# Per-pair staging of the conditioned matrices moved from GpSimd to the Scalar engine, with the offset rows and the register-load helper reorganised

A Trainium2 kernel in raw Bass, reviewed for correctness before it was run.

## The reference

~~~python
import numpy as np
import jax
import jax.numpy as jnp
def _softmax(x, axis=-1):
    return jax.nn.softmax(x, axis=axis)
def _gelu(x):
    return jax.nn.gelu(x, approximate=True)
def _silu(x):
    return jax.nn.silu(x)
def _sigmoid(x):
    return jax.nn.sigmoid(x)
def _layernorm(x, axis=-1, eps=1e-05):
    m = jnp.mean(x, axis=axis, keepdims=True)
    v = jnp.var(x, axis=axis, keepdims=True)
    return (x - m) / jnp.sqrt(v + eps)
def _scatter_add(tgt, idx, src, axis=0):
    return tgt.at[idx].add(src)
def _segment_sum(src, seg, n):
    return jax.ops.segment_sum(src, seg, n)
kernel_name = 'mk_cond_resid_d2_seqx_r4_6943b0'
def setup_inputs(seed: int=0):
    np.random.seed(seed)
    _w = jnp.asarray
    def _rec_inputs():
        import jax
        import jax.numpy as jnp
        _rk = jax.random.key(seed)
        x = -7.109e-05 + 0.9999 * jax.random.normal(jax.random.fold_in(_rk, 1), (128, 64, 1024), jnp.float32)
        _lenS = 64 - jax.random.randint(jax.random.fold_in(_rk, 7), (128,), 0, max(1, 64 // 4) + 1, jnp.int32)
        _lenS2 = 64 - jax.random.randint(jax.random.fold_in(_rk, 8), (128,), 0, max(1, 64 // 4) + 1, jnp.int32)
        itok_B_0_15 = jax.random.randint(jax.random.fold_in(_rk, 11), (128,), 0, 16, jnp.int32)
        itok_B_4_50 = jax.random.randint(jax.random.fold_in(_rk, 12), (128,), 4, 51, jnp.int32)
        return (x, itok_B_0_15, itok_B_4_50)
    x, itok_B_0_15, itok_B_4_50 = _rec_inputs()
    def _L0_cond_setup():
        import jax, jax.numpy as jnp
        import numpy as np
        NUM_CONDITIONS = 16
        IN_CH = 64
        OUT_CH = 64
        B = 64
        T = 1024
        key = jax.random.key(seed)
        k_x, k_w, k_c = jax.random.split(key, 3)
        x = jax.random.normal(k_x, (B, IN_CH, T), dtype=jnp.float32)
        bound = float(np.sqrt(6.0 / IN_CH))
        weights = jax.random.uniform(k_w, (NUM_CONDITIONS, IN_CH, OUT_CH), dtype=jnp.float32, minval=-bound, maxval=bound)
        condition = jax.random.randint(k_c, (B,), 0, NUM_CONDITIONS, dtype=jnp.int64)
        return {'x': x, 'weights': weights, 'condition': condition}
    _L0_cond_all = _L0_cond_setup()
    _L0_cond_in = {k: v for k, v in _L0_cond_all.items() if k in ('weights',)}
    del _L0_cond_all
    def _L1_cond_setup():
        import jax, jax.numpy as jnp
        import numpy as np
        RANK = 16
        ALPHA = 16.0
        SCALING = ALPHA / RANK
        key = jax.random.key(seed)
        k1, k2, k3, k4 = jax.random.split(key, 4)
        batch, n_tok, d_in, d_out, n_adapters, rank = (8, 512, 1024, 1024, 64, RANK)
        x = jax.random.normal(k1, (batch, n_tok, d_in), dtype=jnp.float32)
        A = jax.random.normal(k2, (n_adapters, d_out, rank), dtype=jnp.float32) * 0.02
        B = jax.random.normal(k3, (n_adapters, rank, d_in), dtype=jnp.float32)
        adapter_ids = jax.random.randint(k4, (batch,), 0, n_adapters, dtype=jnp.int32)
        return {'x': x, 'A': A, 'B': B, 'adapter_ids': adapter_ids}
    _L1_cond_all = _L1_cond_setup()
    _L1_cond_in = {k: v for k, v in _L1_cond_all.items() if k in ('A', 'B')}
    del _L1_cond_all
    return {'x': x, 'itok_B_0_15': itok_B_0_15, 'itok_B_4_50': itok_B_4_50, 'L0_cond_weights': _L0_cond_in['weights'], 'L1_cond_A': _L1_cond_in['A'], 'L1_cond_B': _L1_cond_in['B']}
def reference(x, itok_B_0_15, itok_B_4_50, L0_cond_weights, L1_cond_A, L1_cond_B):
    import jax
    import jax.numpy as jnp
    def _L0_cond_ref(x, weights, condition):
        import jax, jax.numpy as jnp
        import numpy as np
        NUM_CONDITIONS = 16
        IN_CH = 64
        OUT_CH = 64
        B = 64
        T = 1024
        W = weights[condition]
        return jnp.einsum('bct,bcd->bdt', x, W)
    def _L1_cond_ref(x, A, B, adapter_ids):
        import jax, jax.numpy as jnp
        import numpy as np
        RANK = 16
        ALPHA = 16.0
        SCALING = ALPHA / RANK
        B_req = B[adapter_ids]
        A_req = A[adapter_ids]
        Bx = jnp.einsum('bni,bri->bnr', x, B_req)
        out = jnp.einsum('bnr,bor->bno', Bx, A_req)
        return out * SCALING
    x = x + _L0_cond_ref(x, L0_cond_weights, itok_B_0_15)
    x = x + _L1_cond_ref(x, L1_cond_A, L1_cond_B, itok_B_4_50)
    return x
_drawn_inputs = setup_inputs
def setup_inputs(seed=0):
    import zlib
    import numpy as np
    out = dict(_drawn_inputs(seed))
    spreads = {}
    factors = {}
    for name, (base, spread) in spreads.items():
        noise = np.random.default_rng([zlib.crc32(name.encode()), seed]).standard_normal(out[name].shape)
        drawn = base * np.exp(spread * noise) if base else spread * noise
        out[name] = jnp.asarray(drawn.astype(out[name].dtype))
    for name, factor in factors.items():
        out[name] = (out[name] * factor).astype(out[name].dtype)
    return out
~~~

## The kernel before

This version passed the check below.

~~~python
from contextlib import ExitStack
import concourse.bass as bass
from concourse import mybir
F32 = mybir.dt.float32
I32 = mybir.dt.int32
ALU = mybir.AluOpType
AX_X = mybir.AxisListType.X
P = 128
UNROLL = 4
A_RAWS = 4
TABLE_UNROLL = 4
def wait(engine, semaphore, value):
    if not isinstance(value, int) or value > 0:
        engine.wait_ge(semaphore, value)
def cond_lora_kernel(nc, x, cond_ids, adapter_ids, cond_w, lora_a, lora_b, out):
    BATCH, C, T = x.shape
    CONDS = cond_w.shape[0]
    ADAPTERS, _, R = lora_a.shape
    PAIRS = BATCH // 2
    CHUNKS = T // P
    BANK = 512
    HALVES = T // BANK
    PER_SLAB = C // R
    SLABS = ADAPTERS // PER_SLAB
    PER_GROUP = P // R
    GROUPS = ADAPTERS // PER_GROUP
    QUADS = 4
    assert 2 * C == P and 2 * R * QUADS == P and CHUNKS == 2 * QUADS and HALVES == 2
    assert PAIRS % UNROLL == 0 and GROUPS % TABLE_UNROLL == 0 and CONDS * C == T
    a_loads = lora_a.rearrange("(g q e) (w s) r -> g q w e (s r)", q=QUADS, e=2, s=32)
    b_loads = lora_b.rearrange("(l g a) r t -> l (a r) g t", g=2, a=PER_GROUP)
    x_pairs = x.rearrange("(n a) c t -> n a c t", a=2)
    out_pairs = out.rearrange("(n a) c t -> n (a c) t", a=2)
    with ExitStack() as ctx:
        def sb(name, shape, dtype=F32):
            return ctx.enter_context(nc.sbuf_tensor(name, shape, dtype))
        def sem(name):
            return ctx.enter_context(nc.semaphore(name))
        at_table = sb("at_table", [P, SLABS, T])
        bt_table = sb("bt_table", [P, CHUNKS, ADAPTERS, R])
        m_table = sb("m_table", [P, CONDS, C])
        ident = sb("ident", [P, P])
        ident2 = sb("ident2", [P, C])
        ids = sb("ids", [1, 2, BATCH], I32)
        offsets = sb("offsets", [1, 4, BATCH], I32)
        in_slab_row = sb("in_slab_row", [1, BATCH], I32)
        slab_row = sb("slab_row", [1, BATCH], I32)
        ids_all = sb("ids_all", [P, BATCH], I32)
        in_slab = sb("in_slab", [P, BATCH], I32)
        slab_mask = sb("slab_mask", [P, PAIRS, PER_SLAB])
        a_raw = sb("a_raw", [P, A_RAWS, 2, 32 * R])
        b_raw = sb("b_raw", [P, 2, 2, T])
        moving = sb("moving", [P, UNROLL, 2, T])
        weights = sb("weights", [P, UNROLL, 2, C])
        b_pair = sb("b_pair", [P, UNROLL, CHUNKS, 2, R])
        x_t = sb("x_t", [P, 2, CHUNKS, P])
        result = sb("result", [P, UNROLL, T])
        bx_parts = sb("bx_parts", [P, P])
        bx = sb("bx", [P, R])
        bx_spread = sb("bx_spread", [P, PER_SLAB, R])
        bank = [ctx.enter_context(nc.psum_tensor(f"bank{k}", [P, BANK], F32)) for k in range(8)]
        out_bank = bank[0:4]
        xt_bank = bank[4:6]
        parts_bank = bank[6]
        spread_bank = bank[7]
        bx_cols = spread_bank[:, 0:P]
        h_cols = spread_bank[:, P : P + C]
        ids_in = sem("ids_in")
        ids_all_in = sem("ids_all_in")
        w_in = sem("w_in")
        clamped = sem("clamped")
        offsets_ready = sem("offsets_ready")
        mask_steps = sem("mask_steps")
        ident_steps = sem("ident_steps")
        ident_ready = sem("ident_ready")
        ident2_ready = sem("ident2_ready")
        m_table_ready = sem("m_table_ready")
        a_raw_in = [sem(f"a_raw_in{k}") for k in range(A_RAWS)]
        b_raw_in = [sem(f"b_raw_in{k}") for k in range(2)]
        b_turned = sem("b_turned")
        b_moved = sem("b_moved")
        a_turned = sem("a_turned")
        a_lower = sem("a_lower")
        a_upper = sem("a_upper")
        x_in = [sem(f"x_in{k}") for k in range(UNROLL)]
        stored = [sem(f"stored{k}") for k in range(UNROLL)]
        xt_done = sem("xt_done")
        xt_moved = sem("xt_moved")
        b_staged = sem("b_staged")
        m_staged = sem("m_staged")
        slab_staged = sem("slab_staged")
        parts_done = sem("parts_done")
        parts_moved = sem("parts_moved")
        bx_done = sem("bx_done")
        bx_summed = sem("bx_summed")
        spread_ready = sem("spread_ready")
        h_done = sem("h_done")
        h_moved = sem("h_moved")
        out_done = sem("out_done")
        out_moved = sem("out_moved")
        block = ctx.enter_context(nc.Block())
        def pairs(engine, step, first=0, last=0):
            turns = PAIRS // UNROLL
            for turn in range(first):
                for slot in range(UNROLL):
                    step(turn * UNROLL + slot, slot, turn)
            with engine.Fori(first, turns - last) as turn:
                for slot in range(UNROLL):
                    step(turn * UNROLL + slot, slot, turn)
            for turn in range(turns - last, turns):
                for slot in range(UNROLL):
                    step(turn * UNROLL + slot, slot, turn)
        @block.sync
        def _(sp):
            sp.dma_start(ids[:, 0, :], cond_ids.rearrange("(o n) -> o n", o=1)).then_inc(ids_in, 16)
            sp.dma_start(ids[:, 1, :], adapter_ids.rearrange("(o n) -> o n", o=1)).then_inc(ids_in, 16)
            def load_b(n):
                k = n % 2
                wait(sp, b_turned, (n - 1) * 4)
                sp.dma_start(b_raw[:, k, :, :], b_loads[n]).then_inc(b_raw_in[k], 16)
            def load_x(pair, slot, turn):
                wait(sp, out_done, (pair - UNROLL + 1) * HALVES)
                sp.dma_start(moving[0:C, slot, 0, :], x_pairs[pair, 0]).then_inc(x_in[slot], 16)
                sp.dma_start(moving[C:P, slot, 1, :], x_pairs[pair, 1]).then_inc(x_in[slot], 16)
            def store(pair, slot, turn):
                sp.wait_ge(out_moved, (pair + 1) * HALVES)
                sp.dma_start(out_pairs[pair], result[:, slot, :]).then_inc(stored[slot], 16)
            load_b(0)
            load_b(1)
            sp.dma_start(m_table[0:C, :, :], cond_w.rearrange("w c d -> c w d")).then_inc(w_in, 16)
            sp.dma_start(m_table[C:P, :, :], cond_w.rearrange("w c d -> c w d")).then_inc(w_in, 16)
            sp.dma_start(ids_all[:, :], adapter_ids.partition_broadcast(P)).then_inc(ids_all_in, 16)
            load_x(0, 0, 0)
            load_x(1, 1, 0)
            for n in range(2, GROUPS // 2):
                load_b(n)
            load_x(2, 2, 0)
            load_x(3, 3, 0)
            with sp.Fori(1, PAIRS // UNROLL) as turn:
                for slot in range(UNROLL):
                    load_x(turn * UNROLL + slot, slot, turn)
                    store((turn - 1) * UNROLL + slot, slot, turn)
            for slot in range(UNROLL):
                store(PAIRS - UNROLL + slot, slot, 0)
            for slot in range(UNROLL):
                sp.wait_ge(stored[slot], 16 * (PAIRS // UNROLL))
        @block.gpsimd
        def _(pool):
            nc.gpsimd.memset(ident[:, :], 0.0).then_inc(ident_steps, 1)
            pool.wait_ge(ident_steps, 1)
            nc.gpsimd.affine_select(
                out=ident[:, :], in_=ident[:, :], compare_op=ALU.not_equal, fill=1.0, base=0,
                pattern=[[-1, P]], channel_multiplier=1,
            ).then_inc(ident_ready, 1)
            for g in range(GROUPS):
                k = g % A_RAWS
                wait(pool, a_turned, g - A_RAWS + 1)
                for q in range(QUADS):
                    pool.dma_start(a_raw[32 * q : 32 * q + 32, k, :, :], a_loads[g, q]).then_inc(a_raw_in[k], 16)
            pool.wait_ge(offsets_ready, 3)
            pool.wait_ge(m_table_ready, 1)
            pool.wait_ge(b_moved, 2 * GROUPS)
            def place(kind, batch, last):
                return nc.values_load(
                    offsets[:, kind, bass.ds(batch, 1)], engines=[mybir.EngineType.Pool], min_val=0, max_val=last,
                    skip_runtime_bounds_check_because="the ids are clamped before offsets are worked out",
                )
            def stage(pair, slot, turn):
                a = [place(2, 2 * pair + h, (ADAPTERS - 1) * R) for h in range(2)]
                w = [place(0, 2 * pair + h, (CONDS - 1) * C) for h in range(2)]
                bt = bt_table[:, :, :, :].rearrange("p j a r -> p j (a r)")
                m = m_table[:, :, :].rearrange("p w d -> p (w d)")
                wait(pool, parts_done, pair - UNROLL + 1)
                for h in range(2):
                    nc.gpsimd.tensor_copy(b_pair[:, slot, :, h, :], bt[:, :, bass.ds(a[h], R)]).then_inc(b_staged, 1)
                wait(pool, out_done, (pair - UNROLL + 1) * HALVES)
                pool.wait_ge(b_staged, 2 * (pair + 1))
                nc.gpsimd.tensor_copy(weights[0:C, slot, 0, :], m[0:C, bass.ds(w[0], C)]).then_inc(m_staged, 1)
                pool.wait_ge(m_staged, 2 * pair + 1)
                nc.gpsimd.tensor_copy(weights[C:P, slot, 1, :], m[C:P, bass.ds(w[1], C)]).then_inc(m_staged, 1)
                pool.wait_ge(m_staged, 2 * pair + 2)
            pairs(pool, stage, first=1)
        @block.scalar
        def _(act):
            with act.Fori(0, GROUPS // TABLE_UNROLL) as turn:
                for k in range(TABLE_UNROLL):
                    g = turn * TABLE_UNROLL + k
                    for u in range(2):
                        act.wait_ge(b_turned, 2 * g + u + 1)
                        nc.scalar.copy(
                            bt_table[:, 4 * u : 4 * u + 4, :, :].rearrange("p j a r -> p j (a r)")[:, :, bass.ds(g * P, P)],
                            bank[2 * k + u][:, :].rearrange("p (j c) -> p j c", c=P),
                        ).then_inc(b_moved, 1)
                    act.wait_ge(a_turned, g + 1)
                    nc.scalar.copy(
                        at_table[C:P, bass.ds(2 * g + 1, 1), :], at_table[0:C, bass.ds(2 * g, 1), :]
                    ).then_inc(a_upper, 1)
            def move_x(pair, slot, half):
                act.wait_ge(xt_done, 2 * pair + half + 1)
                nc.scalar.copy(
                    x_t[:, slot % 2, :, half * C : half * C + C],
                    xt_bank[half][:, :].rearrange("p (j c) -> p j c", c=C),
                ).then_inc(xt_moved, 1)
            def move_out(pair, slot, half):
                act.wait_ge(out_done, HALVES * pair + half + 1)
                nc.scalar.copy(
                    result[:, slot, half * BANK : (half + 1) * BANK], out_bank[2 * (slot % 2) + half][:, :]
                ).then_inc(out_moved, 1)
            def move(pair, slot, turn):
                ahead = (slot + 2) % UNROLL
                last = isinstance(pair, int) and pair + 2 >= PAIRS
                if not last:
                    move_x(pair + 2, ahead, 0)
                if half_wait(turn):
                    act.wait_ge(stored[slot], 16 * turn)
                move_out(pair, slot, 0)
                if not last:
                    move_x(pair + 2, ahead, 1)
                move_out(pair, slot, 1)
            def half_wait(turn):
                return not isinstance(turn, int) or turn > 0
            for pair in range(2):
                for half in range(2):
                    move_x(pair, pair, half)
            pairs(act, move, first=1, last=1)
        @block.vector
        def _(dve):
            dve.wait_ge(ids_in, 32)
            nc.vector.tensor_scalar(offsets[:, 1, :], ids[:, 0, :], 0, CONDS - 1, ALU.max, ALU.min).then_inc(clamped, 1)
            nc.vector.tensor_scalar(ids[:, 1, :], ids[:, 1, :], 0, ADAPTERS - 1, ALU.max, ALU.min).then_inc(clamped, 1)
            dve.wait_ge(clamped, 2)
            nc.vector.tensor_scalar(offsets[:, 0, :], offsets[:, 1, :], C, None, ALU.mult).then_inc(offsets_ready, 1)
            nc.vector.tensor_scalar(offsets[:, 2, :], ids[:, 1, :], R, None, ALU.mult).then_inc(offsets_ready, 1)
            nc.vector.tensor_scalar(in_slab_row[:, :], ids[:, 1, :], PER_SLAB - 1, None, ALU.bitwise_and).then_inc(clamped, 1)
            dve.wait_ge(clamped, 3)
            nc.vector.tensor_tensor(slab_row[:, :], ids[:, 1, :], in_slab_row[:, :], ALU.subtract).then_inc(clamped, 1)
            dve.wait_ge(clamped, 4)
            of_even = slab_row[:, :].rearrange("o (n h) -> o h n", h=2)[:, 0]
            nc.vector.tensor_scalar(of_even, of_even, PER_SLAB, None, ALU.bitwise_xor).then_inc(clamped, 1)
            dve.wait_ge(clamped, 5)
            nc.vector.tensor_scalar(offsets[:, 3, :], slab_row[:, :], T // PER_SLAB, None, ALU.mult).then_inc(offsets_ready, 1)
            dve.wait_ge(ident_ready, 1)
            nc.vector.tensor_tensor(ident2[:, :], ident[:, 0:C], ident[:, C:P], ALU.add).then_inc(ident2_ready, 1)
            dve.wait_ge(ident2_ready, 1)
            dve.wait_ge(w_in, 32)
            nc.vector.tensor_tensor(
                m_table[:, :, :], m_table[:, :, :], ident2[:, :].unsqueeze(1).to_broadcast([P, CONDS, C]), ALU.add
            ).then_inc(m_table_ready, 1)
            dve.wait_ge(ids_all_in, 16)
            nc.vector.tensor_scalar(ids_all[:, :], ids_all[:, :], 0, ADAPTERS - 1, ALU.max, ALU.min).then_inc(mask_steps, 1)
            dve.wait_ge(mask_steps, 1)
            nc.vector.tensor_scalar(in_slab[:, :], ids_all[:, :], PER_SLAB - 1, None, ALU.bitwise_and).then_inc(mask_steps, 1)
            dve.wait_ge(mask_steps, 2)
            own = in_slab[:, :].rearrange("p (n h) -> p h n", h=2)
            for h in range(2):
                rows = slice(h * C, h * C + C)
                for k in range(PER_SLAB):
                    nc.vector.tensor_scalar(slab_mask[rows, :, k], own[rows, h, :], k, None, ALU.is_equal).then_inc(
                        mask_steps, 1
                    )
            dve.wait_ge(mask_steps, 2 + 2 * PER_SLAB)
            for g in range(GROUPS):
                dve.wait_ge(a_raw_in[g % A_RAWS], 16 * QUADS * (g // A_RAWS + 1))
                nc.vector.transpose(
                    at_table[:, 2 * g, :].rearrange("p (w s) -> p s w", s=32),
                    a_raw[:, g % A_RAWS, :, :].rearrange("p e (s r) -> p s e r", r=R),
                ).then_inc(a_turned, 1)
                dve.wait_ge(a_turned, g + 1)
                nc.vector.tensor_copy(at_table[0:C, 2 * g + 1, :], at_table[C:P, 2 * g, :]).then_inc(a_lower, 1)
            dve.wait_ge(a_lower, GROUPS)
            dve.wait_ge(a_upper, GROUPS)
            dve.wait_ge(offsets_ready, 3)
            def stage_slab(pair, slot, h):
                at = nc.values_load(
                    offsets[:, 3, bass.ds(2 * pair + h, 1)], engines=[mybir.EngineType.DVE], min_val=0,
                    max_val=(SLABS - 1) * T,
                    skip_runtime_bounds_check_because="the ids are clamped before offsets are worked out",
                )
                rows = slice(C, P) if h == 0 else slice(0, C)
                wait(dve, out_done, (pair - UNROLL + 1) * HALVES)
                nc.vector.tensor_copy(
                    moving[rows, slot, h, :], at_table[rows, :, :].rearrange("p s t -> p (s t)")[:, bass.ds(at, T)]
                ).then_inc(slab_staged, 1)
            def parts(pair):
                dve.wait_ge(parts_done, pair + 1)
                nc.vector.tensor_copy(bx_parts[:, :], parts_bank[:, 0:P]).then_inc(parts_moved, 1)
            def spread(pair):
                dve.wait_ge(bx_done, pair + 1)
                for h in range(2):
                    rows = slice(h * C, h * C + C)
                    nc.vector.tensor_reduce(
                        bx[rows, :],
                        bx_cols[rows, :].rearrange("p (q h r) -> p h r q", q=QUADS, h=2)[:, h],
                        AX_X, ALU.add,
                    ).then_inc(bx_summed, 1)
                dve.wait_ge(bx_summed, 2 * (pair + 1))
                nc.vector.tensor_tensor(
                    bx_spread[:, :, :],
                    bx[:, :].unsqueeze(1).to_broadcast([P, PER_SLAB, R]),
                    slab_mask[:, bass.ds(pair, 1), :].rearrange("p o k -> p (o k)").unsqueeze(2).to_broadcast([P, PER_SLAB, R]),
                    ALU.mult,
                ).then_inc(spread_ready, 1)
            def move_h(pair, slot):
                dve.wait_ge(h_done, pair + 1)
                nc.vector.tensor_copy(weights[C:P, slot, 0, :], h_cols[C:P, :]).then_inc(h_moved, 1)
                nc.vector.tensor_copy(weights[0:C, slot, 1, :], h_cols[0:C, :]).then_inc(h_moved, 1)
            def step(pair, slot, turn):
                ahead = (slot + 1) % UNROLL
                if isinstance(pair, int) and pair + 1 >= PAIRS:
                    return
                parts(pair + 1)
                stage_slab(pair + 1, ahead, 0)
                spread(pair + 1)
                stage_slab(pair + 1, ahead, 1)
                move_h(pair + 1, ahead)
            parts(0)
            stage_slab(0, 0, 0)
            spread(0)
            stage_slab(0, 0, 1)
            move_h(0, 0)
            pairs(dve, step, first=1, last=1)
        @block.tensor
        def _(pe):
            pe.wait_ge(ident_ready, 1)
            with pe.Fori(0, GROUPS // TABLE_UNROLL) as turn:
                for k in range(TABLE_UNROLL):
                    if k % 2 == 0:
                        pe.wait_ge(b_raw_in[k // 2], 16 * (turn + 1))
                    for u in range(2):
                        for j in range(4):
                            done = nc.tensor.transpose(
                                bank[2 * k + u][:, j * P : (j + 1) * P],
                                b_raw[:, k // 2, k % 2, (4 * u + j) * P : (4 * u + j + 1) * P],
                                ident[:, :],
                            )
                        done.then_inc(b_turned, 1)
                pe.wait_ge(b_moved, 2 * TABLE_UNROLL * (turn + 1))
            def arrived(slot, turn):
                pe.wait_ge(x_in[slot], 32 * (turn + 1))
            def transpose_x(slot, half):
                rows = slice(half * C, half * C + C)
                for j in range(CHUNKS):
                    done = nc.tensor.transpose(
                        xt_bank[half][:, j * C : (j + 1) * C],
                        moving[rows, slot, half, j * P : (j + 1) * P],
                        ident[rows, rows],
                    )
                done.then_inc(xt_done, 1)
            def project(pair, slot):
                pe.wait_ge(xt_moved, 2 * (pair + 1))
                pe.wait_ge(b_staged, 2 * (pair + 1))
                for j in range(CHUNKS):
                    q = j % QUADS
                    done = nc.tensor.matmul(
                        parts_bank[32 * q : 32 * q + 32, 0:P],
                        b_pair[:, slot, j, :, :].rearrange("p h r -> p (h r)"),
                        x_t[:, slot % 2, j, :],
                        start=j < QUADS, stop=j >= QUADS,
                    )
                done.then_inc(parts_done, 1)
            def turn_parts(pair):
                pe.wait_ge(parts_moved, pair + 1)
                nc.tensor.transpose(bx_cols, bx_parts[:, :], ident[:, :]).then_inc(bx_done, 1)
            def apply_m(pair, slot):
                pe.wait_ge(m_table_ready, 1)
                pe.wait_ge(spread_ready, pair + 1)
                pe.wait_ge(m_staged, 2 * (pair + 1))
                for h in range(2):
                    rows = slice(h * C, h * C + C)
                    to = slice(C, P) if h == 0 else slice(0, C)
                    done = nc.tensor.matmul(
                        h_cols[to, :],
                        bx_spread[rows, :, :].rearrange("p k r -> p (k r)"),
                        weights[rows, slot, h, :],
                        start=True, stop=True,
                    )
                done.then_inc(h_done, 1)
            def multiply(pair, slot, half):
                if half == 0:
                    pe.wait_ge(slab_staged, 2 * (pair + 1))
                    pe.wait_ge(h_moved, 2 * (pair + 1))
                wait(pe, out_moved, 2 * (pair - 2) + half + 1)
                for h in range(2):
                    done = nc.tensor.matmul(
                        out_bank[2 * (slot % 2) + half][h * C : h * C + C, :],
                        weights[:, slot, h, :],
                        moving[:, slot, h, half * BANK : (half + 1) * BANK],
                        start=True, stop=True,
                    )
                done.then_inc(out_done, 1)
            def step(pair, slot, turn):
                one = (slot + 1) % UNROLL
                two = (slot + 2) % UNROLL
                static = isinstance(pair, int)
                if not static or pair + 2 < PAIRS:
                    arrived(two, turn + (slot + 2) // UNROLL)
                if not static or pair + 1 < PAIRS:
                    project(pair + 1, one)
                if not static or pair + 2 < PAIRS:
                    transpose_x(two, 0)
                multiply(pair, slot, 0)
                if not static or pair + 1 < PAIRS:
                    turn_parts(pair + 1)
                if not static or pair + 2 < PAIRS:
                    transpose_x(two, 1)
                multiply(pair, slot, 1)
                if not static or pair + 1 < PAIRS:
                    apply_m(pair + 1, one)
            arrived(0, 0)
            transpose_x(0, 0)
            transpose_x(0, 1)
            arrived(1, 0)
            project(0, 0)
            transpose_x(1, 0)
            turn_parts(0)
            transpose_x(1, 1)
            apply_m(0, 0)
            pairs(pe, step, first=1, last=1)
_INS = ["x", "itok_B_0_15", "itok_B_4_50", "L0_cond_weights", "L1_cond_A", "L1_cond_B"]
def kernel(**inputs):
    import numpy as _np
    import concourse.bacc as _bacc
    from concourse import mybir as _mybir
    from concourse.bass_utils import run_bass_kernel_spmd as _run
    nc = _bacc.Bacc("TRN2", target_bir_lowering=False, num_devices=1)
    arrays, args = {}, []
    for name in _INS:
        a = _np.ascontiguousarray(inputs[name])
        arrays[f"in_{name}"] = a
        args.append(nc.dram_tensor(f"in_{name}", a.shape, _mybir.dt.from_np(a.dtype), kind="ExternalInput").ap())
    out = nc.dram_tensor("out_0", arrays["in_x"].shape, _mybir.dt.float32, kind="ExternalOutput").ap()
    cond_lora_kernel(nc, *args, out)
    r = _run(nc, [arrays], core_ids=[0])
    return r.results[0]["out_0"]
~~~

## The change

The GpSimd engine staged both the gathered B columns and the conditioned matrices for every pair, with waits on its own semaphores between the copies. The change leaves GpSimd only the B columns and lets the Scalar engine copy the two conditioned blocks two pairs ahead, in the same place where it already moves the transposed x. One shared `place` helper now loads offsets for all three engines, from three named rows `M_AT`, `B_AT` and `A_AT`. The clamped condition ids get a row of their own, `cond_row`.

~~~diff
--- before.py
+++ after.py
@@ -7,8 +7,9 @@
 AX_X = mybir.AxisListType.X
 P = 128
 UNROLL = 4
 A_RAWS = 4
+M_AT, B_AT, A_AT = range(3)
 TABLE_UNROLL = 4
 def wait(engine, semaphore, value):
     if not isinstance(value, int) or value > 0:
         engine.wait_ge(semaphore, value)
@@ -41,9 +42,10 @@
         m_table = sb("m_table", [P, CONDS, C])
         ident = sb("ident", [P, P])
         ident2 = sb("ident2", [P, C])
         ids = sb("ids", [1, 2, BATCH], I32)
-        offsets = sb("offsets", [1, 4, BATCH], I32)
+        offsets = sb("offsets", [1, 3, BATCH], I32)
+        cond_row = sb("cond_row", [1, BATCH], I32)
         in_slab_row = sb("in_slab_row", [1, BATCH], I32)
         slab_row = sb("slab_row", [1, BATCH], I32)
         ids_all = sb("ids_all", [P, BATCH], I32)
         in_slab = sb("in_slab", [P, BATCH], I32)
@@ -109,8 +111,13 @@
                     step(turn * UNROLL + slot, slot, turn)
             for turn in range(turns - last, turns):
                 for slot in range(UNROLL):
                     step(turn * UNROLL + slot, slot, turn)
+        def place(engine, kind, batch, last):
+            return nc.values_load(
+                offsets[:, kind, bass.ds(batch, 1)], engines=[engine], min_val=0, max_val=last,
+                skip_runtime_bounds_check_because="the ids are clamped before the places are worked out",
+            )
         @block.sync
         def _(sp):
             sp.dma_start(ids[:, 0, :], cond_ids.rearrange("(o n) -> o n", o=1)).then_inc(ids_in, 16)
             sp.dma_start(ids[:, 1, :], adapter_ids.rearrange("(o n) -> o n", o=1)).then_inc(ids_in, 16)
@@ -157,29 +164,17 @@
                 wait(pool, a_turned, g - A_RAWS + 1)
                 for q in range(QUADS):
                     pool.dma_start(a_raw[32 * q : 32 * q + 32, k, :, :], a_loads[g, q]).then_inc(a_raw_in[k], 16)
             pool.wait_ge(offsets_ready, 3)
-            pool.wait_ge(m_table_ready, 1)
             pool.wait_ge(b_moved, 2 * GROUPS)
-            def place(kind, batch, last):
-                return nc.values_load(
-                    offsets[:, kind, bass.ds(batch, 1)], engines=[mybir.EngineType.Pool], min_val=0, max_val=last,
-                    skip_runtime_bounds_check_because="the ids are clamped before offsets are worked out",
-                )
             def stage(pair, slot, turn):
-                a = [place(2, 2 * pair + h, (ADAPTERS - 1) * R) for h in range(2)]
-                w = [place(0, 2 * pair + h, (CONDS - 1) * C) for h in range(2)]
-                bt = bt_table[:, :, :, :].rearrange("p j a r -> p j (a r)")
-                m = m_table[:, :, :].rearrange("p w d -> p (w d)")
+                at = [place(mybir.EngineType.Pool, B_AT, 2 * pair + h, (ADAPTERS - 1) * R) for h in range(2)]
                 wait(pool, parts_done, pair - UNROLL + 1)
                 for h in range(2):
-                    nc.gpsimd.tensor_copy(b_pair[:, slot, :, h, :], bt[:, :, bass.ds(a[h], R)]).then_inc(b_staged, 1)
-                wait(pool, out_done, (pair - UNROLL + 1) * HALVES)
-                pool.wait_ge(b_staged, 2 * (pair + 1))
-                nc.gpsimd.tensor_copy(weights[0:C, slot, 0, :], m[0:C, bass.ds(w[0], C)]).then_inc(m_staged, 1)
-                pool.wait_ge(m_staged, 2 * pair + 1)
-                nc.gpsimd.tensor_copy(weights[C:P, slot, 1, :], m[C:P, bass.ds(w[1], C)]).then_inc(m_staged, 1)
-                pool.wait_ge(m_staged, 2 * pair + 2)
+                    nc.gpsimd.tensor_copy(
+                        b_pair[:, slot, :, h, :],
+                        bt_table[:, :, :, :].rearrange("p j a r -> p j (a r)")[:, :, bass.ds(at[h], R)],
+                    ).then_inc(b_staged, 1)
             pairs(pool, stage, first=1)
         @block.scalar
         def _(act):
             with act.Fori(0, GROUPS // TABLE_UNROLL) as turn:
@@ -205,8 +200,14 @@
                 act.wait_ge(out_done, HALVES * pair + half + 1)
                 nc.scalar.copy(
                     result[:, slot, half * BANK : (half + 1) * BANK], out_bank[2 * (slot % 2) + half][:, :]
                 ).then_inc(out_moved, 1)
+            def stage_m(pair, slot):
+                m = m_table[:, :, :].rearrange("p w d -> p (w d)")
+                at = [place(mybir.EngineType.Activation, M_AT, 2 * pair + h, (CONDS - 1) * C) for h in range(2)]
+                wait(act, out_done, (pair - UNROLL + 1) * HALVES)
+                nc.scalar.copy(weights[0:C, slot, 0, :], m[0:C, bass.ds(at[0], C)]).then_inc(m_staged, 1)
+                nc.scalar.copy(weights[C:P, slot, 1, :], m[C:P, bass.ds(at[1], C)]).then_inc(m_staged, 1)
             def move(pair, slot, turn):
                 ahead = (slot + 2) % UNROLL
                 last = isinstance(pair, int) and pair + 2 >= PAIRS
                 if not last:
@@ -215,31 +216,35 @@
                     act.wait_ge(stored[slot], 16 * turn)
                 move_out(pair, slot, 0)
                 if not last:
                     move_x(pair + 2, ahead, 1)
+                    stage_m(pair + 2, ahead)
                 move_out(pair, slot, 1)
             def half_wait(turn):
                 return not isinstance(turn, int) or turn > 0
+            act.wait_ge(offsets_ready, 3)
+            act.wait_ge(m_table_ready, 1)
             for pair in range(2):
                 for half in range(2):
                     move_x(pair, pair, half)
+                stage_m(pair, pair)
             pairs(act, move, first=1, last=1)
         @block.vector
         def _(dve):
             dve.wait_ge(ids_in, 32)
-            nc.vector.tensor_scalar(offsets[:, 1, :], ids[:, 0, :], 0, CONDS - 1, ALU.max, ALU.min).then_inc(clamped, 1)
+            nc.vector.tensor_scalar(cond_row[:, :], ids[:, 0, :], 0, CONDS - 1, ALU.max, ALU.min).then_inc(clamped, 1)
             nc.vector.tensor_scalar(ids[:, 1, :], ids[:, 1, :], 0, ADAPTERS - 1, ALU.max, ALU.min).then_inc(clamped, 1)
             dve.wait_ge(clamped, 2)
-            nc.vector.tensor_scalar(offsets[:, 0, :], offsets[:, 1, :], C, None, ALU.mult).then_inc(offsets_ready, 1)
-            nc.vector.tensor_scalar(offsets[:, 2, :], ids[:, 1, :], R, None, ALU.mult).then_inc(offsets_ready, 1)
+            nc.vector.tensor_scalar(offsets[:, M_AT, :], cond_row[:, :], C, None, ALU.mult).then_inc(offsets_ready, 1)
+            nc.vector.tensor_scalar(offsets[:, B_AT, :], ids[:, 1, :], R, None, ALU.mult).then_inc(offsets_ready, 1)
             nc.vector.tensor_scalar(in_slab_row[:, :], ids[:, 1, :], PER_SLAB - 1, None, ALU.bitwise_and).then_inc(clamped, 1)
             dve.wait_ge(clamped, 3)
             nc.vector.tensor_tensor(slab_row[:, :], ids[:, 1, :], in_slab_row[:, :], ALU.subtract).then_inc(clamped, 1)
             dve.wait_ge(clamped, 4)
             of_even = slab_row[:, :].rearrange("o (n h) -> o h n", h=2)[:, 0]
             nc.vector.tensor_scalar(of_even, of_even, PER_SLAB, None, ALU.bitwise_xor).then_inc(clamped, 1)
             dve.wait_ge(clamped, 5)
-            nc.vector.tensor_scalar(offsets[:, 3, :], slab_row[:, :], T // PER_SLAB, None, ALU.mult).then_inc(offsets_ready, 1)
+            nc.vector.tensor_scalar(offsets[:, A_AT, :], slab_row[:, :], T // PER_SLAB, None, ALU.mult).then_inc(offsets_ready, 1)
             dve.wait_ge(ident_ready, 1)
             nc.vector.tensor_tensor(ident2[:, :], ident[:, 0:C], ident[:, C:P], ALU.add).then_inc(ident2_ready, 1)
             dve.wait_ge(ident2_ready, 1)
             dve.wait_ge(w_in, 32)
@@ -270,13 +275,9 @@
             dve.wait_ge(a_lower, GROUPS)
             dve.wait_ge(a_upper, GROUPS)
             dve.wait_ge(offsets_ready, 3)
             def stage_slab(pair, slot, h):
-                at = nc.values_load(
-                    offsets[:, 3, bass.ds(2 * pair + h, 1)], engines=[mybir.EngineType.DVE], min_val=0,
-                    max_val=(SLABS - 1) * T,
-                    skip_runtime_bounds_check_because="the ids are clamped before offsets are worked out",
-                )
+                at = place(mybir.EngineType.DVE, A_AT, 2 * pair + h, (SLABS - 1) * T)
                 rows = slice(C, P) if h == 0 else slice(0, C)
                 wait(dve, out_done, (pair - UNROLL + 1) * HALVES)
                 nc.vector.tensor_copy(
                     moving[rows, slot, h, :], at_table[rows, :, :].rearrange("p s t -> p (s t)")[:, bass.ds(at, T)]
~~~

## The check

The check is the build for the chip, then a run in the instruction-level simulator with its race detector on. The run must end, and the outputs must be finite and agree with the reference within bounds. The ways it can end:

A. it passes
B. a data race: two accesses to the same memory (SBUF, PSUM or DRAM) that nothing orders, a PSUM bank conflict among them
C. a semaphore race: a wait that different increments can meet, or an increment or clear that is not ordered with a wait and can change what the wait sees
D. deadlock or hang: instructions wait on each other for ever, whether the build finds the cycle, the simulator stops, or the run times out
E. NaN or inf turns up in an output or on the way
F. wrong values: finite, but they differ from the reference by more than the check allows
G. a read of memory that was never written or still holds another tile's data, or an access out of bounds
H. the build refuses the kernel: no space, an operand or instruction that the hardware rules do not allow, or a check of the builder such as low-precision accumulation
I. the chip stops the program with an error

## The review, before the run

Sizes: 64 pairs, UNROLL 4, 16 turns, CONDS 16, C 64, SLABS 16, GROUPS 8.

**`weights`, the new writer.** ACT writes `weights[0:C, slot, 0, :]` and `weights[C:P, slot, 1, :]`. DVE's `move_h` writes the other two quarters, so the bytes are disjoint.
- PE reads after `pe.wait_ge(m_staged, 2 * (pair + 1))` in `apply_m`. `multiply` for the same pair follows on PE.
- For reuse, `stage_m(pair + 2)` overwrites the slot of pair − 2. Its wait is `(pair + 2 - 4 + 1) * 2 = 2 * (pair - 1)`, which means both halves of `multiply(pair - 2)` are done. ACT has already passed `out_done >= 2 * pair + 1` in `move_out(pair, slot, 0)`, so this wait never blocks.

**Counts of `m_staged`.** The prologue stages pairs 0 and 1. `move(0..61)` stages 2 to 63, because `last` cuts off at `pair + 2 >= PAIRS`. That is 64 pairs and 128 increments, all from ACT in order. The slot is `(slot + 2) % UNROLL`, which is correct for pair + 2.

**Deadlock.**
- PE needs `m_staged` for pair + 1 at the end of `step(pair)`. ACT gives it in `move(pair - 1)`, after `xt_done` from `step(pair - 1)`.
- At the start, `apply_m(0, 0)` needs `stage_m(0)`. That comes after `move_x(0, 0, 1)`, which needs only the first two x transposes.
- `offsets_ready` and `m_table_ready` come from DVE code ahead of its table loop. Apart from DVE's own earlier steps, they wait only on `ident_ready`, `w_in` and `ids_in`, so ACT's new waits close no cycle.

**`b_staged`, the place that deserves the least trust.** The old GpSimd code waited on its own `b_staged` and `m_staged`; those waits are gone. GpSimd may now run several pairs ahead, held only by `wait(pool, parts_done, pair - UNROLL + 1)`.
- PE's wait for `2 * (pair + 1)` is sound only if GpSimd's increments arrive in program order. The Trainium skill's "GPSIMD Engine Reference" says each core starts its next instruction without waiting for the others.
- Every remaining staging copy covers all 128 partitions, so every core works on each copy. Copy N + 1 cannot be complete on all cores before copy N is.
- The old waits stood where the partition range changed: full to `0:C`, to `C:P`, and back to full. There was none between the two B copies. With the half-range copies gone, so is that hazard.
- No GpSimd copy reads what another GpSimd copy wrote.
- ACT's `out_moved` already counts increments with no wait of the engine on its own work, and that version passed.

**`b_pair`.** Reuse is held by `parts_done` of pair − 4, whose increment is on the last projection matmul. `bt_table` is covered by `pool.wait_ge(b_moved, 2 * GROUPS)`, 16 increments in all.

**`m_table`.** GpSimd no longer reads it. ACT does, after `act.wait_ge(m_table_ready, 1)`.

**`offsets`.** The three writes are `M_AT` = id·64, `B_AT` = id·16 and `A_AT` = slab·1024. They give three increments, and all three reading engines wait for 3. The indices agree between writers and `place` calls. `cond_row` is read after `clamped >= 2`. The largest offsets end exactly at the table ends: 960 + 64 = 1024, 1008 + 16 = 1024, 15·1024 + 1024 = 16384.

**Build.** ACT already uses register offsets in `at_table[...]` and copies at start partition 64. Loading a register on ACT is new here, though the same `nc.values_load` served Pool and DVE. SBUF use is unchanged: one 512-byte row left `offsets` and became `cond_row`. Register pressure is two live values per staged pair, against four on GpSimd before.

**PSUM.** No bank changes user or order. `move_x` and `move_out` keep their waits, and `stage_m` touches only SBUF.

**Numerics.** The copies are fp32 to fp32. The matrices and the matmuls are the same.

Chances: A 84%, B 3%, C 6%, D 1%, E 0.5%, F 1.5%, G 1%, H 2.5%, I 0.5%.

Forecast: A

## The result

The version passed the check.

## Which parts matter

Each of these was run through the same check:

- the change without its part at lines 219 to 222 (from `move_out(pair, slot, 1)`) of the kernel before: deadlocked ("DeadlockException: Deadlock detected! / simulate(): machine quiescent with 24 timeline(s) still parked — deadlock: /   core 0 I-1534: parked on DeviceAcquire { device: Engine { engine: PE, component: WAIT_STAGE }, role: OTHER, parts: DeviceParts { mask: 65535, mode: 0 } }")
- the change without its part at lines 225 to 233 (from `pairs(act, move, first=1, last=1)`) of the kernel before: deadlocked ("DeadlockException: Deadlock detected! / simulate(): machine quiescent with 19 timeline(s) still parked — deadlock: /   core 0 I-1107: parked on SemWait { wait: SyncWait { sync_type: semaphore, id: 139, ant_name: Some("h_done"), wait_mode: sem_ge_imm, wait_value: Some(1), wait_reg: None }, receive_overhead_ns: 7 }")

## Why

Two things decide this version: every pair must be staged in time, and each staged buffer must be free when it is written.

**The prologue staging.** In PE's code, `apply_m(0, 0)` stands before the pair loop and waits `pe.wait_ge(m_staged, 2 * (pair + 1))`, that is 2. In ACT's code, `stage_m(pair, pair)` stands before `pairs(act, move, first=1, last=1)`.
- Counting from the hunk header, the part at lines 225 to 233 holds this call together with the rewrites of the `cond_row`, `M_AT` and `B_AT` lines.
- Without that part, ACT's first staging would be in `move(0)`, behind `move_x(2, ...)`. That waits for `xt_done` 5, which PE gives in `step(0)`, after `apply_m(0, 0)`.
- So PE waits for ACT and ACT waits for PE. DVE's `move_h(0, 0)` waits for `h_done` 1, as the tool reports: "h_done" with "wait_value: Some(1)".
- The offset-row rewrites went out in the same run. Their own effect is hidden by the deadlock and was not run.

**The loop staging.** The part at lines 219 to 222 holds `stage_m(pair + 2, ahead)` and ACT's two new waits.
- Without it, `m_staged` stops at 4, from pairs 0 and 1.
- In PE's code, `step(1)` ends with `apply_m(2)`, which needs 6. In ACT's code, `move(2)` begins with `move_x(4, ...)`, which needs a transpose from PE's `step(2)`. PE waits for an increment that no engine will give, and ACT waits for PE.
- The run deadlocked. Its message names only a PE device wait, so the exact instruction is a reading of the code.
- With the call present, the prologue stages 0 and 1, and `move(0)` to `move(61)` stage 2 to 63. That gives 128 increments, which is what PE's last wait asks for.

**Reuse of `weights`.** `stage_m(pair + 2)` writes the slot of pair − 2. Its line `wait(act, out_done, (pair - UNROLL + 1) * HALVES)` asks for `2 * (pair - 1)` in the caller's terms, so both halves of that multiply are done. In the loop, `move_out(pair, slot, 0)` has already waited for `2 * pair + 1`, so this wait is already met when ACT reaches it. Passing `slot` in place of `ahead` would overwrite the matrices of a pair whose second multiply may still be reading them (not run).

**`m_table` and `offsets` on ACT.** `act.wait_ge(offsets_ready, 3)` and `act.wait_ge(m_table_ready, 1)` order ACT's reads after DVE's writes. Whether earlier waits in ACT's table loop would have been enough is not run on its own.

**`b_staged` without GpSimd's own waits.** The skill's "GPSIMD Engine Reference" says the eight cores are not synchronised between Pool instructions. It also says an instruction completes only when all eight have finished.
- Each remaining copy spans all 128 partitions. If every core keeps program order, the increments follow it, and PE's `pe.wait_ge(b_staged, 2 * (pair + 1))` means what it says.
- No remaining copy reads another copy's output.
- Reuse of `b_pair` is held by `wait(pool, parts_done, pair - UNROLL + 1)`.
- Keeping the half-range copies on GpSimd while dropping the waits would have called for this argument to be made afresh for `m_staged` (not run).

The pass shows that this combination holds under the race detector. It does not show that each wait is needed.

## On a chip

The "GPSIMD Engine Reference" page does not say outright that back-to-back Pool instructions raise their semaphore in program order, so the bare `b_staged` count rests on reading that page together with the full-partition copies. Nothing shown says how the kernel runs on a chip.

## The review in hindsight

The review was right with A at 84%. The deciding step was the count "That is 64 pairs and 128 increments, all from ACT in order", joined to the startup check that `stage_m(0)` "comes after `move_x(0, 0, 1)`, which needs only the first two x transposes".

Both runs with a part left out broke there. One loses the prologue staging and the other the loop staging, and each ends in a deadlock.

The place it trusted least, `b_staged`, was closed by the observation that every remaining GpSimd copy covers all partitions. It also noted that the old code had no wait between its two B copies, and that version passed. Neither left-out run restores the dropped waits, so no run isolates that step.

It rightly saw that the reuse wait in `stage_m` can never block. It did not ask whether ACT's two new waits were already implied by the table loop.

## What to carry to other kernels

When a staging step moves to another engine, count its increments over prologue, loop and tail against the consumer's largest wait. Then check that the first staging stands ahead of any wait that depends on its consumer: here, leaving out either the prologue or the loop staging deadlocked. When an engine's waits on its own work are dropped from GpSimd, check that no instruction reads what another core wrote in an earlier instruction with no wait between, since the skill says consecutive Pool instructions are not a barrier between cores.
